# A change to a kernel

A Trainium2 kernel in raw Bass. Each change is traced through the code before it is run; then its result is given, and at the end why.

## The inputs

From the reference program:

~~~python
kernel_name = 'mk_xattn_ffn_d2_seqx_r4_87c2b9'
~~~

The reference program's inputs, by name, type and shape:

~~~text
x: float32 [16, 128, 256]
ctx_1024: float32 [16, 128, 256]
L0_xattn_w_q: float32 [256, 256]
L0_xattn_w_k: float32 [256, 256]
L0_xattn_w_v: float32 [256, 256]
L0_ffn_w12: float32 [8, 1024, 256]
L0_ffn_w3: float32 [8, 256, 512]
L0_ffn_gate_w: float32 [8, 256]
L1_xattn_Wk: float32 [16, 16]
L1_xattn_Wq: float32 [16, 16]
L1_xattn_Wv: float32 [16, 16]
L1_ffn_clip_x: float32 [1]
L1_ffn_clip_down: float32 [1]
L1_ffn_w_gate: float32 [704, 256]
L1_ffn_w_up: float32 [704, 256]
L1_ffn_w_down: float32 [256, 704]
~~~

## The kernel

This version passes the check below. Parts that the changes do not touch are left out, as marked.

~~~python
import concourse.bass as bass
from concourse import mybir
from contextlib import ExitStack
class Tile:
    def __init__(self, t, parity, half):
        self.t, self.p, self.half = t, parity, half
def steps(eng, count, stages, peel=2):
    lead = max(a for a, _ in stages)
    end = (count - lead) // 2 * 2
    def straight(first, last):
        for t in range(first, last):
            for ahead, step in stages:
                if 0 <= t + ahead < count:
                    step(Tile(t + ahead, (t + ahead) % 2, (t + ahead) // 2))
    straight(-lead, peel)
    with eng.Fori(peel // 2, end // 2) as i:
        for p in range(2):
            for ahead, step in stages:
                n = p + ahead
                step(Tile(i * 2 + n, n % 2, i + n // 2))
    straight(end, count)
def each(eng, count, body):
    body(0)
    with eng.Fori(1, count) as i:
        body(i)
def at_least(eng, sem, value):
    if not isinstance(value, int) or value > 0:
        eng.wait_ge(sem, value)
def block_program(nc, x, ctxT, wq0T, wk0T, wv0, experts, gate_wT, wk1, wq1, wv1_blocks,
                  clip_x, clip_down, w_gate, w_up, w_down, out):
    f32, f16, bf16, i32 = mybir.dt.float32, mybir.dt.float16, mybir.dt.bfloat16, mybir.dt.int32
    ALU, ACT, AX = mybir.AluOpType, mybir.ActivationFunctionType, mybir.AxisListType
    REDUCE_MAX = bass.bass_isa.ReduceOp.max
    P = 128
    T, S, D = x.shape
    DC = D // P
    E = gate_wT.shape[1]
    HALF = experts.shape[2]
    H = 2 * HALF * P // (3 * D)
    H2 = 2 * H
    HC = H // P
    TOPK = 2
    YB = 8
    NT = TOPK * T * S // P + E - 1
    DH = wk1.shape[0]
    NH = D // DH
    I = w_gate.shape[0]
    IC = -(-I // P)
    IROWS = [min(P, I - c * P) for c in range(IC)]
    BLK = 512
    NB = T * S // BLK
    EPS = 1e-5
    NEG = -1e30
    QMAX = 127.0
    MAGIC = 1.5 * 2.0 ** 23
    WS = 64.0
    SCALE0 = float(D) ** -0.5
    SCALE1 = float(DH) ** -0.5
    st = ExitStack()
    with st:
        def sb(name, shape, dt=f32):
            return st.enter_context(nc.sbuf_tensor(name, shape, dt))
        def sem(name):
            return st.enter_context(nc.semaphore(name))
        region_w = sb("region_w", [P, E * 2 * HALF])
        region_r = sb("region_r", [P, 6144])
        region_x = sb("region_x", [P, T * D])
        class Carve:
            def __init__(self, region, at=0):
                self.region, self.at = region, at
            def __call__(self, shape, dt=f32):
# ... lines 72 to 84 left out
        xs = sb("xs", [P, T, D])
        stat = sb("stat", [P, T, 6])
# ... lines 87 to 92 left out
        ones = sb("ones", [P, P])
        causal = sb("causal", [P, P])
        below = sb("below", [P, P])
        key8 = sb("key8", [P, T, E])
        tile_no_i = sb("tile_no_i", [P, NT], i32)
        tile_no = sb("tile_no", [P, NT])
        zero_row = sb("zero_row", [P, 2 * D], f16)
        bdv = sb("bdv", [P, P])
        bdq = sb("bdq", [P, P])
        bdq2 = sb("bdq2", [P, 2, P])
        blocks = sb("blocks", [P, P])
        wq1_s = sb("wq1_s", [DH, P])
        wk1_s = sb("wk1_s", [DH, P])
        gwT = sb("gwT", [P, DC, E])
        v1h = sb("v1h", [P, T, NH, DH + 1], f16)
        v1l = sb("v1l", [P, T, NH, DH + 1], f16)
# ... lines 109 to 112 left out
        take = Carve(region_r)
        wqT, wkT, wv, m0 = [take([DC, D]) for _ in range(4)]
        xn, xT, ctT = take([2, D]), take([2, D]), take([2, DC, P])
# ... lines 116 to 120 left out
        take = Carve(region_x)
        raw = take([2, HALF])
        take = Carve(region_x)
        rows = take([T, 2 * D], f16)
        take = Carve(region_w)
        w_high, w_low = take([2 * E, HALF], f16), take([2 * E, HALF], f16)
        def w12_of(w, e, c):
            return w[:, e * 2 + c, 0:H2]
        def w3_of(w, e, c):
            return w[:, e * 2 + c // 2, H2 + c % 2 * D:H2 + (c % 2 + 1) * D]
        take = Carve(region_r)
# ... lines 132 to 134 left out
        take = Carve(region_r)
        sil = take([2, BLK])
        hid = take([2, BLK])
        xgT = take([2, 2 * D], f16)
        hTh, hTl = take([2, BLK], f16), take([2, BLK], f16)
        y_out = take([2, D])
        take = Carve(region_r)
        y_in = take([YB, TOPK, D])
        take = Carve(region_w)
        q1 = take([2, 2, DC, P])
        k1s = take([2, DC, P])
        sc1, pr1 = take([2, 4 * P]), take([2, 4 * P])
        pTh, pTl = take([2, 4 * P], f16), take([2, 4 * P], f16)
        o1 = take([NH, DH])
        nm1 = sb("nm1", [P, 2, 4])
        rc1 = sb("rc1", [P, NH])
        take = Carve(region_r, 1536)
        wraw, wqb = take([2, IC, D]), take([2, IC, D], bf16)
        wdraw = sb("wdraw", [P, DC, I])
        wdqb = sb("wdqb", [P, DC, I], bf16)
        diag = sb("diag", [P, DC, P])
        take = Carve(region_w)
# ... lines 157 to 170 left out
        sig = sb("sig", [P, 4, 2])
# ... lines 172 to 175 left out
        rows_sent = nc.dram_tensor("rows_sent", [NT * P, 2 * D], f16).ap()
        rows_back = nc.dram_tensor("rows_back", [NT * P, D], f32).ap()
        ps = st.enter_context(nc.psum_tensor("ps", [P, 8, 512], f32))
        def bank(n):
            return ps[:, n, :]
# ... lines 181 to 184 left out
        ctx_loaded = [sem("ctx_loaded0"), sem("ctx_loaded1")]
        const_ready = sem("const_ready")
        pool_step = sem("pool_step")
        bd_zero = sem("bd_zero")
        dchain = sem("dchain")
        setup_done = sem("setup_done")
        bdq2_ready = sem("bdq2_ready")
        sig_exp = sem("sig_exp")
        sig_one = sem("sig_one")
        l1q_ready = sem("l1q_ready")
        l1t_done = sem("l1t_done")
        l1t_copied = sem("l1t_copied")
        ln_ve = sem("ln_ve")
# ... lines 198 to 200 left out
        folded, folded_c = sem("folded"), sem("folded_c")
# ... lines 202 to 212 left out
        m_tr, m_trc, m_u, m_s, m_h, m_ht, m_hh, m_hl, m_y, m_yc = [
            sem(n) for n in ("m_tr", "m_trc", "m_u", "m_s", "m_h", "m_ht", "m_hh", "m_hl", "m_y", "m_yc")]
        g_in = [sem(f"g_in{n}") for n in range(YB)]
        c_kin = [sem("c_kin0"), sem("c_kin1")]
        g_one, g_two, g_fin = sem("g_one"), sem("g_two"), sem("g_fin")
        st_done = sem("st_done")
        c_xn, c_tr, c_trc, c_q, c_qc, c_k = [
            sem(n) for n in ("c_xn", "c_tr", "c_trc", "c_q", "c_qc", "c_k")]
        c_s, c_nm, c_sm, c_e, c_t, c_tc, c_tl, c_v, c_fin, c_lk = [
            sem(n) for n in ("c_s", "c_nm", "c_sm", "c_e", "c_t", "c_tc", "c_tl", "c_v", "c_fin", "c_lk")]
        d_z, d_am, d_amr, d_sc, d_lk, d_q, d_qb, d_tr, d_trc = [
            sem(n) for n in ("d_z", "d_am", "d_amr", "d_sc", "d_lk", "d_q", "d_qb", "d_tr", "d_trc")]
        g_p, g_s, g_h, g_am = [sem(n) for n in ("g_p", "g_s", "g_h", "g_am")]
        e_am, e_amr, e_sc, e_a, e_c, e_q, e_y, e_o, e_lk, e_out0, e_out1 = [
# ... lines 227 to 231 left out
        NBD = P // DH
        NW = 2 * IC + DC
        def cols(t):
            return bass.ts(t, P)
        block = st.enter_context(nc.Block())
        @block.sync
        def _(sp):
            x_v = x.rearrange("b s d -> s b d")
            sp.dma_start(xs[:, 0:T // 2, :], x_v[:, 0:T // 2, :]).then_inc(x_loaded, 16)
            sp.dma_start(xs[:, T // 2:T, :], x_v[:, T // 2:T, :]).then_inc(x_loaded, 16)
            for dst, src in ((wqT, wq0T), (wkT, wk0T), (wv, wv0)):
                sp.dma_start(dst, src.rearrange("(c p) h -> p c h", p=P)).then_inc(w_loaded, 16)
            def load_tile(k):
                at_least(sp, a_s, k.t - 1)
                sp.dma_start(ctT[:, k.p, :, :],
                             ctxT[k.t, :, :].rearrange("(c p) s -> p c s", p=P)).then_inc(ctx_loaded[k.p], 16)
                at_least(sp, w_lo, k.t - 1)
                sp.dma_start(raw[:, k.p, :], experts[k.t, :, :]).then_inc(w_in[k.p], 16)
            steps(sp, T, [(2, load_tile)])
            sp.wait_ge(b_rc, T)
            full = I // P
            for n, src in enumerate((w_gate, w_up)):
                sp.dma_start(wraw[:, n, 0:full, :],
                             src[0:full * P, :].rearrange("(c p) d -> p c d", p=P)).then_inc(l1w_loaded, 16)
                sp.dma_start(wraw[0:I - full * P, n, full, :], src[full * P:I, :]).then_inc(l1w_loaded, 16)
            sp.dma_start(wdraw[:, :, :], w_down.rearrange("(c p) i -> p c i", p=P)).then_inc(l1w_loaded, 16)
            def rows_in(k):
                at_least(sp, m_tr, k.t - 1)
                sp.dma_start(xg_in[:, k.p, :], rows_sent[bass.ts(k.t, P), :]).then_inc(m_in[k.p], 16)
            def rows_out(k):
                sp.wait_ge(m_yc, k.t + 1)
                sp.dma_start(rows_back[bass.ts(k.t, P), :], y_out[:, k.p, :]).then_inc(m_back[k.p], 16)
            sp.wait_ge(sent, TOPK * T * 16)
            steps(sp, NT, [(3, rows_in), (0, rows_out)])
            def load_keys(k):
                if isinstance(k.t, int) and k.t == 0:
                    sp.wait_ge(m_y, NT)
                if not isinstance(k.t, int) or k.t >= 2:
                    sp.wait_ge(c_s, (k.t - 1) * 4)
                sp.dma_start(k1s[:, k.p, :, :],
                             ctxT[k.t, :, :].rearrange("(c p) s -> p c s", p=P)).then_inc(c_kin[k.p], 16)
            steps(sp, T, [(2, load_keys)])
            def store(k):
                sp.wait_ge(e_o, k.t + 1)
                sp.dma_start(out[k.t, :, :], oo[:, k.p, :]).then_inc(e_out[k.p], 16)
            steps(sp, T, [(0, store)])
            for p in range(2):
                sp.wait_ge(e_out[p], 16 * (T // 2))
        @block.gpsimd
        def _(pool):
            nc.gpsimd.memset(ident[:, :], 0.0).then_inc(pool_step, 1)
            nc.gpsimd.memset(causal[:, :], 0.0).then_inc(pool_step, 1)
            nc.gpsimd.memset(v1h[:, :, :, DH:DH + 1], 1.0)
            nc.gpsimd.memset(v1l[:, :, :, DH:DH + 1], 0.0)
            nc.gpsimd.memset(zero_row[:, :], 0.0).then_inc(zero_ready, 1)
            nc.gpsimd.memset(ones[:, :], 1.0).then_inc(pool_step, 1)
            for j in range(E):
                nc.gpsimd.memset(key8[:, :, j:j + 1], float(E - j))
# ... lines 290 to 305 left out
            nc.gpsimd.tensor_copy(ident_h[:, :], ident[:, :])
            nc.gpsimd.tensor_copy(ident_b[:, :], ident[:, :]).then_inc(const_ready, 1)
            pool.wait_ge(r_slot, 1)
            pool.wait_ge(zeroed, 16)
            for t in range(T):
                for j in range(TOPK):
# ... lines 312 to 315 left out
            for p in range(2):
                pool.wait_ge(m_back[p], 16 * ((NT + 1 - p) // 2))
            for t in range(T):
                if t >= YB:
                    pool.wait_ge(g_two, t - YB + 1)
                for j in range(TOPK):
                    pool.indirect_dma_start(
                        out=y_in[:, t % YB, j, :], in_=rows_back[:, :], out_offset=None,
                        in_offset=bass.IndirectOffsetOnAxis(ap=slot_i[:, t, j:j + 1], axis=0)
                    ).then_inc(g_in[t % YB], 16)
            pool.wait_ge(d_am, 1)
            nc.gpsimd.partition_all_reduce(am[:, 1:2], am[:, 0:1], P, REDUCE_MAX).then_inc(d_amr, 1)
            pool.wait_ge(e_am, 1)
            nc.gpsimd.partition_all_reduce(am[:, 5:6], am[:, 4:5], P, REDUCE_MAX).then_inc(e_amr, 1)
        @block.tensor
        def _(pe):
            mm = nc.tensor.matmul
            pe.wait_ge(const_ready, 1)
            pe.wait_ge(w_loaded, 48)
            pe.wait_ge(bd_loaded, 16 * 6)
            for m in range(DC):
                for c in range(DC):
                    mm(bank(0)[:, m * D:(m + 1) * D], wqT[:, c, m * P:(m + 1) * P], wkT[:, c, :],
                       start=(c == 0), stop=(c == DC - 1))
            mm(bank(1)[:, 0:P], wq1_s[:, :], wk1_s[:, :], start=True, stop=True).then_inc(folded, 1)
            pe.wait_ge(folded_c, 1)
            def transposes(k):
                pe.wait_ge(a_xn, k.t + 1)
                for c in range(DC):
                    last = nc.tensor.transpose(bank(0)[:, c * P:(c + 1) * P],
                                               xn[:, k.p, c * P:(c + 1) * P], ident[:, :])
                last.then_inc(a_tr, 1)
# ... lines 348 to 363 left out
            def scores(k):
                pe.wait_ge(a_qkc, k.t + 1)
                for c in range(DC):
                    last = mm(bank(6 + k.p)[:, D:D + P], gT[:, k.p, c * P:(c + 1) * P],
                              ctT[:, k.p, c, :], start=(c == 0), stop=(c == DC - 1))
                last.then_inc(a_s, 1)
            def prob_transpose(k):
                pe.wait_ge(a_e, k.t + 1)
                nc.tensor.transpose(bank(6 + k.p)[:, D + P:D + 2 * P], pr[:, k.p, :],
                                    ident[:, :]).then_inc(a_pt, 1)
            def attend(k):
                pe.wait_ge(a_ptc, k.t + 1)
                pe.wait_ge(a_vl, k.t + 1)
                mm(bank(4 + k.p)[:, 0:D], prT[:, k.p, :], v0[:, k.p, :], start=True,
                   stop=True).then_inc(a_o, 1)
            steps(pe, T, [(0, scores), (1, projections), (0, prob_transpose), (2, transposes), (0, attend)])
            pe.wait_ge(a_fin, T)
            def b_transposes(k):
                pe.wait_ge(b_xn, k.t + 1)
                for c in range(DC):
                    last = nc.tensor.transpose(bank(k.p)[:, c * P:(c + 1) * P],
                                               xn[:, k.p, c * P:(c + 1) * P], ident[:, :])
                last.then_inc(b_tr, 1)
            def router(k):
                pe.wait_ge(b_f, k.t + 1)
                at_least(pe, b_rc, k.t - 1)
                for c in range(DC):
                    last = mm(bank(2 + k.p)[:, 0:E], xT[:, k.p, c * P:(c + 1) * P], gwT[:, c, :],
                              start=(c == 0), stop=(c == DC - 1))
                last.then_inc(b_r, 1)
# ... lines 394 to 427 left out
            def m_transposes(k):
                pe.wait_ge(m_in[k.p], (k.half + 1) * 16)
                bk = bank(0).bitcast(f16)
                for c in range(2 * DC):
                    last = nc.tensor.transpose(bk[:, c * P:(c + 1) * P],
                                               xg_in[:, k.p, c * P:(c + 1) * P], ident_h[:, :])
                last.then_inc(m_tr, 1)
            def up(k):
                e = pe.value_load(tile_e[0:1, bass.ts(k.t, 1)], min_val=0, max_val=E - 1)
                pe.wait_ge(m_trc, k.t + 1)
                terms = [(a, w, c) for c in range(DC) for a, w in ((0, w_high), (0, w_low), (DC, w_high))]
                for n in range(2):
                    for m, (a, w, c) in enumerate(terms):
                        last = mm(bank(1 + 2 * k.p + n), xgT[:, k.p, (a + c) * P:(a + c + 1) * P],
                                  w12_of(w, e, c)[:, n * H:(n + 1) * H],
                                  start=(m == 0), stop=(m == len(terms) - 1))
                last.then_inc(m_u, 1)
            def h_transposes(k):
                pe.wait_ge(m_h, k.t + 1)
                for c in range(HC):
                    last = nc.tensor.transpose(bank(5)[:, c * P:(c + 1) * P],
                                               hid[:, k.p, c * P:(c + 1) * P], ident[:, :])
                last.then_inc(m_ht, 1)
            def down(k):
                e = pe.value_load(tile_e[0:1, bass.ts(k.t, 1)], min_val=0, max_val=E - 1)
                pe.wait_ge(m_hl, k.t + 1)
                terms = [(a, w, c) for c in range(HC) for a, w in ((hTh, w_high), (hTh, w_low), (hTl, w_high))]
                for m, (a, w, c) in enumerate(terms):
                    last = mm(bank(6 + k.p)[:, 0:D], a[:, k.p, c * P:(c + 1) * P], w3_of(w, e, c),
                              start=(m == 0), stop=(m == len(terms) - 1))
                last.then_inc(m_y, 1)
            pe.wait_ge(r_slot, 1)
            steps(pe, NT, [(1, up), (2, m_transposes), (0, down), (1, h_transposes)])
            def c_transposes(k):
                pe.wait_ge(c_xn, k.t + 1)
                for c in range(DC):
                    last = nc.tensor.transpose(bank(1)[:, c * P:(c + 1) * P],
                                               xn[:, 0, c * P:(c + 1) * P], ident[:, :])
                last.then_inc(c_tr, 1)
            def c_project(k):
                pe.wait_ge(c_trc, k.t + 1)
                for par in range(2):
                    last = mm(bank(1)[:, par * D:(par + 1) * D], bdq2[:, par, :], xT[:, 0, 0:D],
                              start=True, stop=True)
                last.then_inc(c_q, 1)
            def c_scores(s):
                def step(k):
                    if s == 0:
                        pe.wait_ge(c_qc, k.t + 1)
                        pe.wait_ge(c_kin[k.p], (k.half + 1) * 16)
                    for c in range(DC):
                        for par in range(2):
                            last = mm(bank(4 + s)[:, (2 * c + par) * P:(2 * c + par + 1) * P],
                                      q1[32 * s:32 * s + 32, k.p, par, c, :],
                                      k1s[32 * s:32 * s + 32, k.p, c, :], start=True, stop=True)
                    last.then_inc(c_s, 1)
                return step
            def c_ptrans(s):
                def step(k):
                    pe.wait_ge(c_e, k.t * 4 + (s + 1))
                    for j in range(4):
                        last = nc.tensor.transpose(bank(2 + s % 2)[:, j * P:(j + 1) * P],
                                                   pr1[:, s % 2, j * P:(j + 1) * P], ident[:, :])
                    last.then_inc(c_t, 1)
                return step
            def c_values(s):
                def step(k):
                    pe.wait_ge(c_tl, k.t * 4 + (s + 1))
                    if s == 0:
                        at_least(pe, c_fin, k.t)
                    for c in range(DC):
                        for par in range(2):
                            h = c * NBD + 2 * s + par
                            at = (2 * c + par) * P
                            terms = ((pTh, v1h), (pTh, v1l), (pTl, v1h))
                            for m, (a, v) in enumerate(terms):
                                last = mm(bank(0)[:, h * (DH + 1):(h + 1) * (DH + 1)],
                                          a[:, s % 2, at:at + P], v[:, k.t, h, :],
                                          start=(m == 0), stop=(m == len(terms) - 1))
                    last.then_inc(c_v, 1)
                return step
            pe.wait_ge(st_done, 1)
            stages = []
            for s in range(4):
# ... lines 512 to 519 left out
            def d_transposes(k):
                pe.wait_ge(d_qb, k.t + 1)
                at_least(pe, d_trc, k.t - 1)
                bk = bank(k.p).bitcast(bf16)
                for c in range(DC):
                    last = nc.tensor.transpose(bk[:, c * P:(c + 1) * P], zqb[:, k.p, c * P:(c + 1) * P],
                                               ident_b[:, :])
                last.then_inc(d_tr, 1)
# ... lines 528 to 530 left out
            def gate_up(b):
                for c in range(IC):
                    r = IROWS[c]
                    if c < IC - 1:
                        back = c - 1 if c == IC - 2 else c - 2
                        at_least(pe, g_h, b * IC + back if back > 0 else b * IC)
                    for w in range(2):
                        for dk in range(DC):
                            last = mm(ps[0:r, 2 * (c % 3) + w, :], wguT[:, w, dk, c * P:c * P + r],
                                      zqT[:, dk, bass.ts(b, BLK)], start=(dk == 0), stop=(dk == DC - 1))
                    last.then_inc(g_p, 1)
            each(pe, NB, gate_up)
            pe.wait_ge(g_am, NB * IC)
            def last_down(b):
                pe.wait_ge(e_q, (b + 1) * IC)
                for j in range(BLK // P):
                    at_least(pe, e_f, b * 4 + (j - 1))
                    for c in range(IC):
                        r = IROWS[c]
                        last = mm(bank(6 + j % 2)[:, 0:D], hq[0:r, c, j * P:(j + 1) * P], wdT[0:r, c, :],
                                  start=(c == 0), stop=(c == IC - 1))
                    last.then_inc(e_y, 1)
            each(pe, NB, last_down)
        @block.scalar
        def _(act):
# ... lines 556 to 568 left out
            def roots(n):
                act.wait_ge(ln_ve, n + 1)
                act.activation(root, var_eps, ACT.Sqrt).then_inc(ln_root, 1)
            roots(0)
            def transposed(k):
                act.wait_ge(a_tr, k.t + 1)
                at_least(act, a_qk, k.t - 1)
                act.copy(xT[:, k.p, :], bank(0)[:, 0:D]).then_inc(a_trc, 1)
            def qk_copy(k):
                act.wait_ge(a_qk, k.t + 1)
                act.copy(gT[:, k.p, :], bank(2 + k.p)[:, 0:D]).then_inc(a_qkc, 1)
            def v_copy(k):
                act.wait_ge(a_v, k.t + 1)
                act.copy(v0[:, k.p, :], bank(4 + k.p)[:, 0:D])
                act.copy(v1h[:, k.t, :, 0:DH],
                         bank(4 + k.p)[:, D:2 * D].rearrange("p (h e) -> p h e", e=DH)).then_inc(a_vc, 1)
            def exps(k):
                act.wait_ge(a_sm, k.t + 1)
                act.activation(pr[:, k.p, :], sc[:, k.p, :], ACT.Exp, bias=nmax[:, k.p:k.p + 1],
                               accum_out=psum_row[:, k.p:k.p + 1]).then_inc(a_e, 1)
            def pt_copy(k):
                act.wait_ge(a_pt, k.t + 1)
                act.copy(prT[:, k.p, :], bank(6 + k.p)[:, D + P:D + 2 * P]).then_inc(a_ptc, 1)
            act.wait_ge(const_ready, 1)
            nc.scalar.preload_act_table(ACT.Exp)
            def weights_high(k):
                act.wait_ge(w_in[k.p], (k.half + 1) * 16)
                act.mul(w_high[:, k.t, :], raw[:, k.p, :], WS).then_inc(w_hi, 1)
# ... lines 597 to 600 left out
            def b_high(k):
                act.wait_ge(b_xn, k.t + 1)
                act.copy(rows[:, k.t, 0:D], xn[:, k.p, :]).then_inc(b_hi, 1)
                act.wait_ge(b_tr, k.t + 1)
                at_least(act, b_r, k.t - 1)
                act.copy(xT[:, k.p, 0:D], bank(k.p)[:, 0:D]).then_inc(b_f, 1)
# ... lines 607 to 626 left out
            act.wait_ge(l1t_done, n + 1)
            act.copy(wdrow[:, :], bank(0)[:, 0:D]).then_inc(l1t_copied, 1)
            nc.scalar.preload_act_table(ACT.Silu)
            def m_tcopy(k):
                act.wait_ge(m_tr, k.t + 1)
                act.copy(xgT[:, k.p, :], bank(0).bitcast(f16)[:, 0:2 * D]).then_inc(m_trc, 1)
            def silu(k):
                act.wait_ge(m_u, k.t + 1)
                act.activation(sil[:, k.p, :], bank(1 + 2 * k.p), ACT.Silu, scale=1.0 / WS).then_inc(m_s, 1)
            def high(k):
                act.wait_ge(m_ht, k.t + 1)
                act.copy(hTh[:, k.p, :], bank(5)).then_inc(m_hh, 1)
            steps(act, NT, [(1, silu), (2, m_tcopy), (1, high)])
            roots(2)
            nc.scalar.preload_act_table(ACT.Exp)
            def c_xcopy(k):
                act.wait_ge(c_tr, k.t + 1)
                act.copy(xT[:, 0, 0:D], bank(1)[:, 0:D]).then_inc(c_trc, 1)
            def c_qcopy(k):
                act.wait_ge(c_q, k.t + 1)
                act.copy(q1[:, k.p, :, :, :].rearrange("p a c s -> p (a c s)"), bank(1)).then_inc(c_qc, 1)
            def c_exp(s):
                def step(k):
                    act.wait_ge(c_sm, k.t * 4 + (s + 1))
                    at_least(act, c_t, k.t * 4 + (s - 1))
                    act.activation(pr1[:, s % 2, :], sc1[:, s % 2, :], ACT.Exp).then_inc(c_e, 1)
                return step
            def c_ptcopy(s):
                def step(k):
                    act.wait_ge(c_t, k.t * 4 + (s + 1))
                    act.copy(pTh[:, s % 2, :], bank(2 + s % 2)).then_inc(c_tc, 1)
                return step
            stages = []
# ... lines 660 to 669 left out
            def z_int(k):
                act.wait_ge(d_q, k.t + 1)
                at_least(act, d_tr, k.t - 1)
                act.activation(zqb[:, k.p, :], zqa[:, k.p, :], ACT.Copy, bias=-MAGIC).then_inc(d_qb, 1)
            def z_tcopy(k):
                act.wait_ge(d_tr, k.t + 1)
                act.copy(zqT[:, :, cols(k.t)],
                         bank(k.p).bitcast(bf16)[:, 0:D].rearrange("p (c s) -> p c s", c=DC)).then_inc(d_trc, 1)
            steps(act, T, [(1, z_int), (0, z_tcopy)])
            def gate_silu(b):
                for c in range(IC):
                    r = IROWS[c]
                    act.wait_ge(g_p, b * IC + (c + 1))
                    at_least(act, g_h, b * IC + (c - 1))
                    act.activation(sil_g[0:r, c % 2, :], ps[0:r, 2 * (c % 3), :], ACT.Silu,
                                   scale=gu[0:r, 0, c:c + 1]).then_inc(g_s, 1)
            each(act, NB, gate_silu)
            act.wait_ge(e_sc, 1)
            def hidden_scale(b):
                for c in range(IC):
                    r = IROWS[c]
                    at_least(act, e_q, b * IC + (c - 1))
                    act.activation(hqa[0:r, c % 2, :], hs[0:r, c, bass.ts(b, BLK)], ACT.Copy,
                                   bias=MAGIC, scale=am[0:r, 7:8]).then_inc(e_a, 1)
            each(act, NB, hidden_scale)
        @block.vector
        def _(dve):
            chain = [0]
            def link(ins):
                chain[0] += 1
                ins.then_inc(dchain, 1)
                dve.wait_ge(dchain, chain[0])
            ts, tt, stt = nc.vector.tensor_scalar, nc.vector.tensor_tensor, nc.vector.scalar_tensor_tensor
            dve.wait_ge(const_ready, 1)
            dve.wait_ge(folded, 1)
            link(tt(bdq[:, :], bank(1)[:, 0:P], blocks[:, :], ALU.mult))
            link(nc.vector.memset(bdq2[:, :, :], 0.0))
            for par in range(2):
                v = bdq2[:, par, :].rearrange("p (g a e) -> p g a e", a=2, e=DH)[:, :, par, :]
                u = bdq[:, :].rearrange("p (g a e) -> p g a e", a=2, e=DH)[:, :, par, :]
                last = ts(v, u, SCALE1, None, ALU.mult)
            last.then_inc(bdq2_ready, 1)
            dve.wait_ge(sig_exp, 1)
            link(ts(sig[:, 1, :], sig[:, 0, :], 1.0, None, ALU.add))
            link(nc.vector.reciprocal(sig[:, 2, :], sig[:, 1, :]))
            def statistics(sem_name):
                with dve.Fori(0, T) as t:
                    last = nc.vector.bn_stats(stat[:, t, :], xs[:, t, :])
                    last.then_inc(sem_name, 1)
            def rstds(n, sem_name, count):
                dve.wait_ge(sem_name, count)
                me, mo, ve, vo = stat[:, :, 1], stat[:, :, 4], stat[:, :, 2], stat[:, :, 5]
                link(tt(ln_a, me, mo, ALU.add))
                link(ts(mean, ln_a, 0.5, None, ALU.mult))
                link(tt(ln_b, me, mo, ALU.subtract))
                link(tt(ln_c, ln_b, ln_b, ALU.mult))
                link(tt(ln_a, ve, vo, ALU.add))
                link(ts(ln_b, ln_a, 1.0 / D, EPS, ALU.mult, ALU.add))
                stt(var_eps, ln_c, 0.25, ln_b, ALU.mult, ALU.add).then_inc(ln_ve, 1)
                dve.wait_ge(ln_root, n + 1)
                link(nc.vector.reciprocal(rstd, root))
                link(tt(ln_a, rstd, rstd, ALU.mult))
                link(tt(ln_b, ln_a, var_eps, ALU.mult))
                link(ts(ln_c, ln_b, -0.5, 1.5, ALU.mult, ALU.add))
                link(tt(rstd, rstd, ln_c, ALU.mult))
            def normalise(dst, k):
                return ts(dst, xs[:, k.t, :], mean[:, cols1(k.t)], rstd[:, cols1(k.t)],
                          ALU.subtract, ALU.mult)
            def cols1(t):
                return bass.ts(t, 1)
            dve.wait_ge(x_loaded, 32)
            statistics(st0)
            rstds(0, st0, T)
            def a_norm(k):
                at_least(dve, a_tr, k.t - 1)
                normalise(xn[:, k.p, :], k).then_inc(a_xn, 1)
            def a_mask(k):
                dve.wait_ge(a_s, k.t + 1)
                stt(sc[:, k.p, :], bank(6 + k.p)[:, D:D + P], SCALE0, causal[:, :], ALU.mult,
                    ALU.add).then_inc(a_lk, 1)
                dve.wait_ge(a_lk, k.t + 1)
                nc.vector.tensor_reduce(nmax[:, k.p:k.p + 1], sc[:, k.p, :], axis=AX.X, op=ALU.max,
                                        negate=True).then_inc(a_sm, 1)
            def a_v_low(k):
                dve.wait_ge(a_vc, k.t + 1)
                tt(v1l[:, k.t, :, 0:DH], bank(4 + k.p)[:, D:2 * D].rearrange("p (h e) -> p h e", e=DH),
                   v1h[:, k.t, :, 0:DH], ALU.subtract).then_inc(a_vl, 1)
            def a_finish(k):
                dve.wait_ge(a_o, k.t + 1)
                nc.vector.reciprocal(prcp[:, k.p:k.p + 1], psum_row[:, k.p:k.p + 1]).then_inc(a_f1, 1)
                dve.wait_ge(a_f1, k.t + 1)
                stt(xs[:, k.t, :], bank(4 + k.p)[:, 0:D], prcp[:, k.p:k.p + 1], xs[:, k.t, :],
                    ALU.mult, ALU.add).then_inc(a_f2, 1)
                dve.wait_ge(a_f2, k.t + 1)
                nc.vector.bn_stats(stat[:, k.t, :], xs[:, k.t, :]).then_inc(a_fin, 1)
            def weights_low(k):
                dve.wait_ge(w_hi, k.t + 1)
                stt(w_low[:, k.t, :], raw[:, k.p, :], WS, w_high[:, k.t, :], ALU.mult,
                    ALU.subtract).then_inc(w_lo, 1)
            steps(dve, T, [(0, a_mask), (3, a_norm), (1, a_v_low), (0, a_finish), (0, weights_low)])
            rstds(1, a_fin, T)
            def b_norm(k):
                at_least(dve, b_tr, k.t - 1)
                at_least(dve, b_lo, k.t - 1)
                normalise(xn[:, k.p, :], k).then_inc(b_xn, 1)
            def b_route(k):
                dve.wait_ge(b_r, k.t + 1)
                nc.vector.tensor_copy(rsc[:, k.t, :], bank(2 + k.p)[:, 0:E]).then_inc(b_rc, 1)
            def b_low(k):
                dve.wait_ge(b_hi, k.t + 1)
                tt(rows[:, k.t, D:2 * D], xn[:, k.p, :], rows[:, k.t, 0:D], ALU.subtract).then_inc(b_lo, 1)
            steps(dve, T, [(1, b_norm), (0, b_low), (0, b_route)])
            def wide(v):
                return v.unsqueeze(2).to_broadcast([P, T, E])
# ... lines 784 to 787 left out
            def first_of(scores_ap, top, one):
                link(nc.vector.tensor_reduce(top, scores_ap, axis=AX.X, op=ALU.max))
                link(tt(hit, scores_ap, wide(top), ALU.is_equal))
                link(tt(hit, hit, key8[:, :, :], ALU.mult))
                link(nc.vector.tensor_reduce(pick, hit, axis=AX.X, op=ALU.max))
                link(tt(one, key8[:, :, :], wide(pick), ALU.is_equal))
# ... lines 794 to 803 left out
            def running(a, b, width, axis_slice):
                shift = 1
                while shift < width:
                    nc.vector.tensor_copy(axis_slice(b, 0, shift), axis_slice(a, 0, shift))
                    link(tt(axis_slice(b, shift, width), axis_slice(a, shift, width),
                            axis_slice(a, 0, width - shift), ALU.add))
                    a, b = b, a
                    shift *= 2
                return a, b
# ... lines 813 to 868 left out
            def hidden(k):
                dve.wait_ge(m_s, k.t + 1)
                stt(hid[:, k.p, :], bank(2 + 2 * k.p), 1.0 / WS, sil[:, k.p, :], ALU.mult,
                    ALU.mult).then_inc(m_h, 1)
            def low(k):
                dve.wait_ge(m_hh, k.t + 1)
                tt(hTl[:, k.p, :], bank(5), hTh[:, k.p, :], ALU.subtract).then_inc(m_hl, 1)
            def back(k):
                dve.wait_ge(m_y, k.t + 1)
                at_least(dve, m_back[k.p], k.half * 16)
                ts(y_out[:, k.p, :], bank(6 + k.p)[:, 0:D], 1.0 / WS, None, ALU.mult).then_inc(m_yc, 1)
            steps(dve, NT, [(1, hidden), (0, back), (1, low)])
            for t in range(T):
                p = t % YB
                dve.wait_ge(g_in[p], 32 * (t // YB + 1))
                stt(xs[:, t, :], y_in[:, p, 0, :], rs[:, 6, t:t + 1], xs[:, t, :], ALU.mult,
                    ALU.add).then_inc(g_one, 1)
                dve.wait_ge(g_one, t + 1)
                stt(xs[:, t, :], y_in[:, p, 1, :], rs[:, 7, t:t + 1], xs[:, t, :], ALU.mult,
                    ALU.add).then_inc(g_two, 1)
            dve.wait_ge(g_two, T)
            statistics(st2)
            rstds(2, st2, T)
            nc.vector.memset(rc1[:, :], 0.0).then_inc(st_done, 1)
            def c_norm(k):
                at_least(dve, c_tr, k.t)
                normalise(xn[:, 0, :], k).then_inc(c_xn, 1)
            def c_shift(s):
                def step(k):
                    b4 = bank(4 + s).rearrange("p (h s) -> p h s", h=4)
                    o4 = sc1[:, s % 2, :].rearrange("p (h s) -> p h s", h=4)
                    dve.wait_ge(c_s, k.t * 4 + (s + 1))
                    at_least(dve, c_e, k.t * 4 + (s - 1))
                    nc.vector.tensor_reduce(nm1[:, s % 2, :], b4, axis=AX.X, op=ALU.max,
                                            negate=True).then_inc(c_nm, 1)
                    dve.wait_ge(c_nm, k.t * 4 + (s + 1))
                    tt(o4, b4, nm1[:, s % 2, :].unsqueeze(2).to_broadcast([P, 4, P]),
                       ALU.add).then_inc(c_sm, 1)
                return step
            def c_low(s):
                def step(k):
                    dve.wait_ge(c_tc, k.t * 4 + (s + 1))
                    tt(pTl[:, s % 2, :], bank(2 + s % 2), pTh[:, s % 2, :], ALU.subtract).then_inc(c_tl, 1)
                return step
            def c_finish(k):
                dve.wait_ge(c_v, k.t * 4 + 4)
                o = bank(0)[:, 0:NH * (DH + 1)].rearrange("p (h e) -> p h e", e=DH + 1)
                nc.vector.reciprocal(rc1[:, :], o[:, :, DH]).then_inc(c_f1, 1)
                dve.wait_ge(c_f1, k.t + 1)
                tt(o1[:, :, :], o[:, :, 0:DH], rc1[:, :].unsqueeze(2).to_broadcast([P, NH, DH]),
                   ALU.mult).then_inc(c_f2, 1)
                dve.wait_ge(c_f2, k.t + 1)
                tt(xs[:, k.t, :], xs[:, k.t, :], o1[:, :, :].rearrange("p h e -> p (h e)"),
                   ALU.add).then_inc(c_f3, 1)
                dve.wait_ge(c_f3, k.t + 1)
                nc.vector.bn_stats(stat[:, k.t, :], xs[:, k.t, :]).then_inc(c_fin, 1)
            stages = []
            for s in range(4):
                if s == 0:
                    stages.append((2, c_norm))
                stages.append(((s + 1) // 4, c_low((s + 1) % 4)))
                stages.append(((s + 3) // 4, c_shift((s + 3) % 4)))
            stages.append((0, c_finish))
            steps(dve, T, stages)
            rstds(3, c_fin, T)
            z = region_w[:, 0:T * D].rearrange("p (t d) -> p t d", d=D)
            with dve.Fori(0, T) as t:
                ts(z[:, t, :], xs[:, t, :], mean[:, cols1(t)], rstd[:, cols1(t)], ALU.subtract,
                   ALU.mult).then_inc(d_z, 1)
                dve.wait_ge(d_z, t + 1)
                nc.vector.tensor_reduce(zam[:, cols1(t)], z[:, t, :], axis=AX.X, op=ALU.max,
                                        apply_absolute_value=True).then_inc(d_lk, 1)
            dve.wait_ge(d_lk, T)
            nc.vector.tensor_reduce(am[:, 0:1], zam[:, :], axis=AX.X, op=ALU.max).then_inc(d_am, 1)
            dve.wait_ge(d_amr, 1)
            link(ts(am[:, 2:3], am[:, 1:2], sig[:, 2, 0:1], 1.0 / QMAX, ALU.mult, ALU.mult))
            link(nc.vector.reciprocal(am[:, 3:4], am[:, 2:3]))
            link(ts(gu[:, :, :].rearrange("p w c -> p (w c)"), wsc[:, 0:2 * IC], am[:, 2:3], None, ALU.mult))
            def z_quant(k):
                at_least(dve, d_qb, k.t - 1)
                ts(zqa[:, k.p, :], z[:, k.t, :], am[:, 3:4], MAGIC, ALU.mult, ALU.add).then_inc(d_sc, 1)
                dve.wait_ge(d_sc, k.t + 1)
                ts(zqa[:, k.p, :], zqa[:, k.p, :], MAGIC + QMAX, MAGIC - QMAX - 1.0, ALU.min,
                   ALU.max).then_inc(d_q, 1)
# ... lines 953 to 993 left out
def kernel(**inputs):
# ... lines 995 to 998 left out
    def blocks(w, n):
        d = w.shape[0]
        out = _np.zeros((n * d, n * d), w.dtype)
        for i in range(n):
            out[i * d:(i + 1) * d, i * d:(i + 1) * d] = w.T
        return out
    P = 128
    w12, w3 = _np.asarray(inputs['L0_ffn_w12']), _np.asarray(inputs['L0_ffn_w3'])
    E, H2, D = w12.shape
# ... lines 1008 to 1011 left out
    laid = {
# ... lines 1013 to 1019 left out
        'wk1': _np.tile(inputs['L1_xattn_Wk'], (1, heads)),
        'wq1': _np.tile(inputs['L1_xattn_Wq'], (1, heads)),
# ... lines 1022 to 1030 left out
    for name, value in laid.items():
        a = _np.ascontiguousarray(value)
        arrays[f"in_{name}"] = a
        args.append(nc.dram_tensor(f"in_{name}", a.shape, _mybir.dt.from_np(a.dtype), kind="ExternalInput").ap())
    shape = inputs['x'].shape
    res = nc.dram_tensor("out_x", shape, _mybir.dt.float32, kind="ExternalOutput").ap()
# ... lines 1037 to 1040 left out
~~~

## The check

Each version is built for the chip and then run in the instruction-level simulator with its race detector on. The run must end, and the outputs must be finite and agree with the reference within bounds. A version can fail by a data race, a semaphore race, a deadlock, NaN or inf, wrong values, a read of memory that it has not written, or a refusal by the build. The simulator fills memory that was never written with NaN and refuses most reads of bytes that still belong to an earlier tile. The race detector takes semaphore waits and drains, with what follows from them, as order. Queue order serves between TensorE's matmuls and transposes, except in the row-tile case below; on another engine it does not order a compute instruction's write after an earlier compute instruction's read, whatever the distance. It also counts as data races, when nothing orders them, two engines on one PSUM bank and 32-partition quadrant, reads included; two matmuls from different row tiles of one tiling mode into one bank and quadrant; and two Pool instructions in which different Q7 cores both read or both write the same 16 partitions, the cores being counted from each operand's start partition. A wait on an engine's compute instruction covers its earlier compute instructions. Most reads of SBUF or PSUM bytes last written under another tensor's name are refused, padding included.

## Change 1, to the kernel above

~~~diff
--- before.py
+++ after.py
@@ -56,6 +56,7 @@
     WS = 64.0
     SCALE0 = float(D) ** -0.5
     SCALE1 = float(DH) ** -0.5
+    BIASED = (1, 3)
     st = ExitStack()
     with st:
         def sb(name, shape, dt=f32):
@@ -98,8 +99,8 @@
         tile_no = sb("tile_no", [P, NT])
         zero_row = sb("zero_row", [P, 2 * D], f16)
         bdv = sb("bdv", [P, P])
-        bdq = sb("bdq", [P, P])
-        bdq2 = sb("bdq2", [P, 2, P])
+        bdqs = sb("bdqs", [P, P])
+        parity = sb("parity", [P, 2])
         blocks = sb("blocks", [P, P])
         wq1_s = sb("wq1_s", [DH, P])
         wk1_s = sb("wk1_s", [DH, P])
@@ -141,12 +142,15 @@
         take = Carve(region_r)
         y_in = take([YB, TOPK, D])
         take = Carve(region_w)
-        q1 = take([2, 2, DC, P])
         k1s = take([2, DC, P])
+        qh, ql = take([2, DC, P], f16), take([2, DC, P], f16)
+        kh, kl = take([2, DC, 2, P], f16), take([2, DC, 2, P], f16)
+        khl = take([2, DC, P], f16)
+        vch, vcl = take([2, NH, DH + 1], f16), take([2, NH, DH + 1], f16)
         sc1, pr1 = take([2, 4 * P]), take([2, 4 * P])
         pTh, pTl = take([2, 4 * P], f16), take([2, 4 * P], f16)
         o1 = take([NH, DH])
-        nm1 = sb("nm1", [P, 2, 4])
+        nm1 = sb("nm1", [P, 4, 4])
         rc1 = sb("rc1", [P, NH])
         take = Carve(region_r, 1536)
         wraw, wqb = take([2, IC, D]), take([2, IC, D], bf16)
@@ -188,7 +192,6 @@
         bd_zero = sem("bd_zero")
         dchain = sem("dchain")
         setup_done = sem("setup_done")
-        bdq2_ready = sem("bdq2_ready")
         sig_exp = sem("sig_exp")
         sig_one = sem("sig_one")
         l1q_ready = sem("l1q_ready")
@@ -216,8 +219,8 @@
         c_kin = [sem("c_kin0"), sem("c_kin1")]
         g_one, g_two, g_fin = sem("g_one"), sem("g_two"), sem("g_fin")
         st_done = sem("st_done")
-        c_xn, c_tr, c_trc, c_q, c_qc, c_k = [
-            sem(n) for n in ("c_xn", "c_tr", "c_trc", "c_q", "c_qc", "c_k")]
+        c_xn, c_tr, c_trc, c_q, c_qc, c_ql, c_kh, c_kl, c_k = [
+            sem(n) for n in ("c_xn", "c_tr", "c_trc", "c_q", "c_qc", "c_ql", "c_kh", "c_kl", "c_k")]
         c_s, c_nm, c_sm, c_e, c_t, c_tc, c_tl, c_v, c_fin, c_lk = [
             sem(n) for n in ("c_s", "c_nm", "c_sm", "c_e", "c_t", "c_tc", "c_tl", "c_v", "c_fin", "c_lk")]
         d_z, d_am, d_amr, d_sc, d_lk, d_q, d_qb, d_tr, d_trc = [
@@ -266,8 +269,7 @@
             def load_keys(k):
                 if isinstance(k.t, int) and k.t == 0:
                     sp.wait_ge(m_y, NT)
-                if not isinstance(k.t, int) or k.t >= 2:
-                    sp.wait_ge(c_s, (k.t - 1) * 4)
+                at_least(sp, c_k, k.t - 1)
                 sp.dma_start(k1s[:, k.p, :, :],
                              ctxT[k.t, :, :].rearrange("(c p) s -> p c s", p=P)).then_inc(c_kin[k.p], 16)
             steps(sp, T, [(2, load_keys)])
@@ -323,6 +325,26 @@
                         out=y_in[:, t % YB, j, :], in_=rows_back[:, :], out_offset=None,
                         in_offset=bass.IndirectOffsetOnAxis(ap=slot_i[:, t, j:j + 1], axis=0)
                     ).then_inc(g_in[t % YB], 16)
+            def operands(k):
+                pool.wait_ge(c_kin[k.p], (k.half + 1) * 16)
+                if isinstance(k.t, int) and k.t < 2:
+                    pool.wait_ge(m_y, NT)
+                else:
+                    pool.wait_ge(c_v, (k.t - 1) * 4)
+                nc.gpsimd.tensor_copy(khl[:, 0, :, :], k1s[:, k.p, :, :]).then_inc(c_kh, 1)
+                nc.gpsimd.tensor_copy(vch[:, k.p, :, :], v1h[:, k.t, :, :])
+                nc.gpsimd.tensor_copy(vcl[:, k.p, :, :], v1l[:, k.t, :, :])
+                pool.wait_ge(c_kh, k.t + 1)
+                nc.gpsimd.tensor_tensor(khl[:, 1, :, :], k1s[:, k.p, :, :], khl[:, 0, :, :],
+                                        ALU.subtract).then_inc(c_kl, 1)
+                pool.wait_ge(c_kl, k.t + 1)
+                for n, to in enumerate((kh, kl)):
+                    for par in range(2):
+                        ins = nc.gpsimd.tensor_scalar(to[:, k.p, :, par, :], khl[:, n, :, :],
+                                                      parity[:, par:par + 1], None, ALU.mult)
+                ins.then_inc(c_k, 1)
+            pool.wait_ge(st_done, 1)
+            steps(pool, T, [(0, operands)])
             pool.wait_ge(d_am, 1)
             nc.gpsimd.partition_all_reduce(am[:, 1:2], am[:, 0:1], P, REDUCE_MAX).then_inc(d_amr, 1)
             pool.wait_ge(e_am, 1)
@@ -466,20 +488,20 @@
                 last.then_inc(c_tr, 1)
             def c_project(k):
                 pe.wait_ge(c_trc, k.t + 1)
-                for par in range(2):
-                    last = mm(bank(1)[:, par * D:(par + 1) * D], bdq2[:, par, :], xT[:, 0, 0:D],
-                              start=True, stop=True)
+                last = mm(bank(1)[:, 0:D], bdqs[:, :], xT[:, 0, 0:D], start=True, stop=True)
                 last.then_inc(c_q, 1)
             def c_scores(s):
                 def step(k):
                     if s == 0:
-                        pe.wait_ge(c_qc, k.t + 1)
-                        pe.wait_ge(c_kin[k.p], (k.half + 1) * 16)
+                        pe.wait_ge(c_ql, k.t + 1)
+                        pe.wait_ge(c_k, k.t + 1)
+                    strip = slice(32 * s, 32 * s + 32)
                     for c in range(DC):
-                        for par in range(2):
-                            last = mm(bank(4 + s)[:, (2 * c + par) * P:(2 * c + par + 1) * P],
-                                      q1[32 * s:32 * s + 32, k.p, par, c, :],
-                                      k1s[32 * s:32 * s + 32, k.p, c, :], start=True, stop=True)
+                        terms = ((qh, kh), (qh, kl), (ql, kh))
+                        for m, (a, b) in enumerate(terms):
+                            last = mm(bank(4 + s)[:, 2 * c * P:(2 * c + 2) * P], a[strip, k.p, c, :],
+                                      b[strip, k.p, c, :, :].rearrange("p a s -> p (a s)"),
+                                      start=(m == 0), stop=(m == len(terms) - 1))
                     last.then_inc(c_s, 1)
                 return step
             def c_ptrans(s):
@@ -499,10 +521,10 @@
                         for par in range(2):
                             h = c * NBD + 2 * s + par
                             at = (2 * c + par) * P
-                            terms = ((pTh, v1h), (pTh, v1l), (pTl, v1h))
+                            terms = ((pTh, vch), (pTh, vcl), (pTl, vch))
                             for m, (a, v) in enumerate(terms):
                                 last = mm(bank(0)[:, h * (DH + 1):(h + 1) * (DH + 1)],
-                                          a[:, s % 2, at:at + P], v[:, k.t, h, :],
+                                          a[:, s % 2, at:at + P], v[:, k.p, h, :],
                                           start=(m == 0), stop=(m == len(terms) - 1))
                     last.then_inc(c_v, 1)
                 return step
@@ -644,12 +666,19 @@
                 act.copy(xT[:, 0, 0:D], bank(1)[:, 0:D]).then_inc(c_trc, 1)
             def c_qcopy(k):
                 act.wait_ge(c_q, k.t + 1)
-                act.copy(q1[:, k.p, :, :, :].rearrange("p a c s -> p (a c s)"), bank(1)).then_inc(c_qc, 1)
+                act.copy(qh[:, k.p, :, :].rearrange("p c s -> p (c s)"), bank(1)[:, 0:D]).then_inc(c_qc, 1)
             def c_exp(s):
                 def step(k):
                     act.wait_ge(c_sm, k.t * 4 + (s + 1))
                     at_least(act, c_t, k.t * 4 + (s - 1))
-                    act.activation(pr1[:, s % 2, :], sc1[:, s % 2, :], ACT.Exp).then_inc(c_e, 1)
+                    if s in BIASED:
+                        for j in range(4):
+                            last = act.activation(pr1[:, s % 2, j * P:(j + 1) * P],
+                                                  bank(4 + s)[:, j * P:(j + 1) * P], ACT.Exp,
+                                                  bias=nm1[:, s, j:j + 1])
+                    else:
+                        last = act.activation(pr1[:, s % 2, :], sc1[:, s % 2, :], ACT.Exp)
+                    last.then_inc(c_e, 1)
                 return step
             def c_ptcopy(s):
                 def step(k):
@@ -700,22 +729,11 @@
                 ins.then_inc(dchain, 1)
                 dve.wait_ge(dchain, chain[0])
             ts, tt, stt = nc.vector.tensor_scalar, nc.vector.tensor_tensor, nc.vector.scalar_tensor_tensor
-            dve.wait_ge(const_ready, 1)
-            dve.wait_ge(folded, 1)
-            link(tt(bdq[:, :], bank(1)[:, 0:P], blocks[:, :], ALU.mult))
-            link(nc.vector.memset(bdq2[:, :, :], 0.0))
-            for par in range(2):
-                v = bdq2[:, par, :].rearrange("p (g a e) -> p g a e", a=2, e=DH)[:, :, par, :]
-                u = bdq[:, :].rearrange("p (g a e) -> p g a e", a=2, e=DH)[:, :, par, :]
-                last = ts(v, u, SCALE1, None, ALU.mult)
-            last.then_inc(bdq2_ready, 1)
-            dve.wait_ge(sig_exp, 1)
-            link(ts(sig[:, 1, :], sig[:, 0, :], 1.0, None, ALU.add))
-            link(nc.vector.reciprocal(sig[:, 2, :], sig[:, 1, :]))
             def statistics(sem_name):
-                with dve.Fori(0, T) as t:
-                    last = nc.vector.bn_stats(stat[:, t, :], xs[:, t, :])
-                    last.then_inc(sem_name, 1)
+                with dve.Fori(0, T // 4) as q:
+                    for i in range(4):
+                        t = q * 4 + i
+                        nc.vector.bn_stats(stat[:, t, :], xs[:, t, :]).then_inc(sem_name, 1)
             def rstds(n, sem_name, count):
                 dve.wait_ge(sem_name, count)
                 me, mo, ve, vo = stat[:, :, 1], stat[:, :, 4], stat[:, :, 2], stat[:, :, 5]
@@ -739,6 +757,15 @@
                 return bass.ts(t, 1)
             dve.wait_ge(x_loaded, 32)
             statistics(st0)
+            dve.wait_ge(const_ready, 1)
+            dve.wait_ge(folded, 1)
+            stt(bdqs[:, :], bank(1)[:, 0:P], SCALE1, blocks[:, :], ALU.mult, ALU.mult)
+            nc.vector.tensor_reduce(parity[:, :],
+                                    blocks[:, :].rearrange("p (g a e) -> p a g e", a=2, e=DH)[:, :, :, 0],
+                                    axis=AX.X, op=ALU.max)
+            dve.wait_ge(sig_exp, 1)
+            link(ts(sig[:, 1, :], sig[:, 0, :], 1.0, None, ALU.add))
+            link(nc.vector.reciprocal(sig[:, 2, :], sig[:, 1, :]))
             rstds(0, st0, T)
             def a_norm(k):
                 at_least(dve, a_tr, k.t - 1)
@@ -898,11 +925,17 @@
                     b4 = bank(4 + s).rearrange("p (h s) -> p h s", h=4)
                     o4 = sc1[:, s % 2, :].rearrange("p (h s) -> p h s", h=4)
                     dve.wait_ge(c_s, k.t * 4 + (s + 1))
+                    if s in BIASED:
+                        at_least(dve, c_e, k.t * 4 + (s - 3))
+                        nc.vector.tensor_reduce(nm1[:, s, :], b4, axis=AX.X, op=ALU.max,
+                                                negate=True).then_inc(c_sm, 1)
+                        return
                     at_least(dve, c_e, k.t * 4 + (s - 1))
-                    nc.vector.tensor_reduce(nm1[:, s % 2, :], b4, axis=AX.X, op=ALU.max,
+                    nc.vector.tensor_reduce(nm1[:, s, :], b4, axis=AX.X, op=ALU.max,
                                             negate=True).then_inc(c_nm, 1)
-                    dve.wait_ge(c_nm, k.t * 4 + (s + 1))
-                    tt(o4, b4, nm1[:, s % 2, :].unsqueeze(2).to_broadcast([P, 4, P]),
+                    shifted = [g for g in range(4) if g not in BIASED]
+                    dve.wait_ge(c_nm, k.t * len(shifted) + (shifted.index(s) + 1))
+                    tt(o4, b4, nm1[:, s, :].unsqueeze(2).to_broadcast([P, 4, P]),
                        ALU.add).then_inc(c_sm, 1)
                 return step
             def c_low(s):
@@ -910,6 +943,10 @@
                     dve.wait_ge(c_tc, k.t * 4 + (s + 1))
                     tt(pTl[:, s % 2, :], bank(2 + s % 2), pTh[:, s % 2, :], ALU.subtract).then_inc(c_tl, 1)
                 return step
+            def c_qlow(k):
+                dve.wait_ge(c_qc, k.t + 1)
+                tt(ql[:, k.p, :, :].rearrange("p c s -> p (c s)"), bank(1)[:, 0:D],
+                   qh[:, k.p, :, :].rearrange("p c s -> p (c s)"), ALU.subtract).then_inc(c_ql, 1)
             def c_finish(k):
                 dve.wait_ge(c_v, k.t * 4 + 4)
                 o = bank(0)[:, 0:NH * (DH + 1)].rearrange("p (h e) -> p h e", e=DH + 1)
@@ -928,6 +965,8 @@
                     stages.append((2, c_norm))
                 stages.append(((s + 1) // 4, c_low((s + 1) % 4)))
                 stages.append(((s + 3) // 4, c_shift((s + 3) % 4)))
+                if s == 3:
+                    stages.append((2, c_qlow))
             stages.append((0, c_finish))
             steps(dve, T, stages)
             rstds(3, c_fin, T)
~~~

### Trace

1. Hunks in order.
 - `BIASED = (1, 3)` is a new constant.
 - `bdq`/`bdq2` become `bdqs [P, P]` and `parity [P, 2]`.
 - The `region_w` carve drops `q1` and adds `qh, ql, kh, kl, khl, vch, vcl`. `nm1` grows to `[P, 4, 4]`.
 - `bdq2_ready` goes; `c_ql, c_kh, c_kl` arrive.
 - `load_keys` waits on `c_k` instead of `c_s`.
 - Pool gains `operands`, with `st_done` first.
 - PE: `c_project` is one matmul into bank 1; `c_scores` uses three f16 terms into bank 4+s; `c_values` reads `vch`/`vcl`.
 - ACT: `c_qcopy` writes `qh`; `c_exp` for s = 1, 3 reads bank 4+s with a bias.
 - DVE: setup moves after `statistics(st0)`, which is unrolled by 4; `c_shift` splits by `BIASED`; `c_qlow` is added at ahead 2.

2. Carve and legality. `region_w` holds `E * 2 * HALF` words per partition, enough for all expert weights in two f16 halves. The new tiles are a few hundred words each, so the growth is small. Pool touches only SBUF (`k1s`, `khl`, `v1h`, `v1l`, `parity`), and the Trainium skill's ban on PSUM for GpSimd is respected. `nm1[:, s, j:j+1]` is a `[P, 1]` bias, which ACTIVATE takes. Nothing is illegal here.

3. Setup. `stt(bdqs, bank(1)[:, 0:P], SCALE1, blocks)` follows `folded`, and DVE also waits `const_ready` before it, so `blocks` is ready. `parity` is the maximum over g of `blocks` at columns (g, a, 0), so a row gets 1 for its own head parity. Masking k by rows replaces masking q by rows, so the scores are the same sums. Neither write is linked, but the next `link` on `sig` waits on a later DVE instruction and so covers both. No printed line waits on the removed `bdq2_ready`. `c_project` reads `bdqs` after `c_trc`, which follows `c_xn` from DVE. Ordered.

4. Bank 1. For tile t+2, the readers are `c_xcopy`, `c_qcopy`, then `c_qlow` after `c_qc`. Could `c_transposes` of t+3 overwrite it while `c_qlow` reads? It waits `c_xn >= t+4`, and `c_norm(t+3)` is issued on DVE after `c_qlow(t+2)`. A wait on that instruction covers the earlier one. Closed.

5. Scores bank. In bank 4+s, group c = 0 finishes all three terms before c = 1 starts, so clearing the bits harms nothing. Strips s use different banks, so row tiles do not collide. The new ACT read of banks 5 and 7 must finish before the next `c_scores(s)`. PE's stage list is left out; `c_ptrans(s)` waits `c_e` up to that exp, but its place relative to the next scores cannot be seen.

6. Shift counts. `c_nm` gets two increments per tile, with waits 2t+1 for s = 0 and 2t+2 for s = 2. This matches the DVE order 3(t), 0, 1, 2 of t+1. `nm1[:, 1]` is rewritten at t after `c_e >= 4t-2`, which is exp 1 of t-1. `nm1[:, 3]` is rewritten after `c_e >= 4t`, which is exp 3 of t-1. `sc1[0]` at s = 2 waits 4t+1 (exp 0), and at s = 0 waits 4t-1 (exp 2 of t-1). All match.

7. Pool double buffers. `kh`, `kl`, `vch`, `vcl` use `k.p`. At t = 2 the wait is `c_v >= 4`, so values 3 of tile 0 is complete, and scores of tile 0 precede it through their data. `k1s` is reloaded for t after `c_k >= t-1`, so operands of t-2 are done. At t = 0 and 1 `m_y >= NT` frees the expert weights. `v1h` and `v1l` were filled in the first phase: PE waited on `a_vl`, and `m_y` follows. Fine.

8. `khl` has no `k.p` index. Its two planes are n = 0 and n = 1, shared by all tiles. Does each write wait for the previous tile's reads? Plane 1 is written after `pool.wait_ge(c_kh, k.t + 1)`, a wait on this tile's copy, which covers all earlier Pool compute instructions. Plane 0 is written by `tensor_copy(khl[:, 0, :, :], ...)`, before that wait. Its preceding reads in tile t-1 are the `tensor_tensor` and the two `tensor_scalar` with n = 0.

9. Middle trip for plane 0, t = 2. The wait is `c_v >= 4`, values 3 of tile 0. That needs `c_low(3)` of tile 0, which on DVE follows `c_shift(0)` of tile 1 (stages `(1, c_shift(0))` then `(0, c_low(3))`). That shift waits `c_s` for tile 1, and `c_scores(0)` of tile 1 waits `c_k >= 2`, so operands of tile 1 have finished. The same chain holds for every t >= 2, the last included.

10. First trips, t = 0 then t = 1. Tile 0 ends with four `tensor_scalar`, the last incrementing `c_k` to 1. Pool does not wait on it. Tile 1 waits `c_kin[1] >= 16`; `load_keys(1)` has `at_least(sp, c_k, 0)`, which issues nothing, so that DMA says nothing of tile 0's operands. Then, since `k.t < 2`, it waits `m_y >= NT`, met long before. So the tile 1 copy into `khl[:, 0]` follows tile 0's `tensor_scalar` reads of `khl[:, 0]` with only Pool queue order between them.

11. Does queue order suffice? The check says that off TensorE it does not order a write after an earlier read, whatever the distance. The waits inside tile 0 (`c_kh >= 1`, `c_kl >= 1`) come before the `tensor_scalar` reads and so do not cover them. The `tensor_tensor` read is covered by `c_kl >= 1`; the two n = 0 `tensor_scalar` reads are not. The Trainium skill's GPSIMD page also says completion does not hold back the next Pool instruction, though on silicon each core works through its own 16 partitions in sequence. Under the detector this is an unordered write after read.

12. Remaining places. `c_qlow` sits before `c_finish` on DVE and needs `c_project(t+2)`; a cycle would require PE to place that after a wait on `c_fin`, and those lines are left out. Pool's `c_v >= 4(t-1)` needs only operands up to t-1, so no printed cycle appears. `statistics` issues the same T increments if T divides by 4.

13. Weighing. The `khl[:, 0]` pair at tiles 0 and 1 is unordered on every schedule, since no printed wait between them covers tile 0's products. The unseen PE stage order is only a possible further fault. Values would probably be right, but the detector is expected to report a data race on `khl` first.

Verdict before the run: it fails with a data race (chance of passing: 8 in 100).

### Result

The version failed with a data race.

~~~text
RaceCondition: Single-core race (core 0)
WRITE(region_w) without proper synchronization with prior op READ(region_w) which is Pool instruction #98, but this WRITE is only synchronized with Pool instructions through #96.
Prior Instruction I-492 :  PL TensorScalarPtr out=[dt.float16@region_w_set+2176:[[49152, 128], [256, 2], [1, 128]]] in=[dt.float16@region_w_set+4096:[[49152, 128], [1, 256]], dt.float32@parity_set+1:[[2, 128], [1, 1]]] op0=AluOpType.mult reverse0=False op1=AluOpType.bypass reverse1=False apply_transpose=False is_tensor_scalar_addr=False is_scalar_tensor_tensor=False is_tensor_tensor_scan=False negate_second_output=False 
Current Instruction I-497 :  PL TensorCopy wait:S[m_y]>=39 out=[dt.float16@region_w_set+4096:[[49152, 128], [1, 256]]] in=[dt.float32@region_w_set+256:[[24576, 128], [1, 256]]]  update:S[c_kh]++1
~~~

## Why change 1 failed

Another version passed the same check. Against the failing version:

~~~diff
--- before.py
+++ after.py
@@ -145,7 +145,7 @@
         k1s = take([2, DC, P])
         qh, ql = take([2, DC, P], f16), take([2, DC, P], f16)
         kh, kl = take([2, DC, 2, P], f16), take([2, DC, 2, P], f16)
-        khl = take([2, DC, P], f16)
+        khl = [take([2, DC, P], f16) for _ in range(2)]
         vch, vcl = take([2, NH, DH + 1], f16), take([2, NH, DH + 1], f16)
         sc1, pr1 = take([2, 4 * P]), take([2, 4 * P])
         pTh, pTl = take([2, 4 * P], f16), take([2, 4 * P], f16)
@@ -331,17 +331,21 @@
                     pool.wait_ge(m_y, NT)
                 else:
                     pool.wait_ge(c_v, (k.t - 1) * 4)
-                nc.gpsimd.tensor_copy(khl[:, 0, :, :], k1s[:, k.p, :, :]).then_inc(c_kh, 1)
+                at_least(pool, c_k, k.t - 1)
+                nc.gpsimd.tensor_tensor(khl[k.p][:, 0, :, :], k1s[:, k.p, :, :],
+                                        ones[:, :].unsqueeze(1).to_broadcast([P, DC, P]),
+                                        ALU.mult).then_inc(c_kh, 1)
                 nc.gpsimd.tensor_copy(vch[:, k.p, :, :], v1h[:, k.t, :, :])
                 nc.gpsimd.tensor_copy(vcl[:, k.p, :, :], v1l[:, k.t, :, :])
                 pool.wait_ge(c_kh, k.t + 1)
-                nc.gpsimd.tensor_tensor(khl[:, 1, :, :], k1s[:, k.p, :, :], khl[:, 0, :, :],
+                nc.gpsimd.tensor_tensor(khl[k.p][:, 1, :, :], k1s[:, k.p, :, :], khl[k.p][:, 0, :, :],
                                         ALU.subtract).then_inc(c_kl, 1)
                 pool.wait_ge(c_kl, k.t + 1)
                 for n, to in enumerate((kh, kl)):
                     for par in range(2):
-                        ins = nc.gpsimd.tensor_scalar(to[:, k.p, :, par, :], khl[:, n, :, :],
-                                                      parity[:, par:par + 1], None, ALU.mult)
+                        ins = nc.gpsimd.tensor_tensor(
+                            to[:, k.p, :, par, :], khl[k.p][:, n, :, :],
+                            parity[:, par:par + 1].unsqueeze(2).to_broadcast([P, DC, P]), ALU.mult)
                 ins.then_inc(c_k, 1)
             pool.wait_ge(st_done, 1)
             steps(pool, T, [(0, operands)])
~~~

Pool's `operands` keeps one `khl` for all tiles. Tile 0 ends with four `tensor_scalar`; the two with n = 0 read `khl[:, 0]`. I-492 is the second: it uses `parity` at +1, reads at 4096 and writes `kh` at 2176, which is 2048 + 128. Tile 1 starts with I-497, the `tensor_copy` into 4096 from `k1s` at +256, that is `k1s[:, 1]`.

Between them Pool takes only `c_kin[1]` and `m_y`, neither of which depends on tile 0's products. Its last own wait, `c_kl >= 1`, covers the subtract, #96. So #98 is uncovered, as the message says. The deciding rule is the check's: queue order off TensorE does not order a write after an earlier read.

The repair gives each parity its own `khl` and adds `at_least(pool, c_k, k.t - 1)`, so `khl[k.p]` is rewritten only after tile t-2's products. For the reported pair, tiles 0 and 1, the separate buffers alone remove the fault, since at t = 1 the added wait issues nothing; from t = 2 the wait states directly that tile t-2's products are done, which the order that step 9 found through `c_v` implies. The changes of `tensor_copy` and `tensor_scalar` to `tensor_tensor` add no order.

A chip would likely not be harmed: these operands start at partition 0, and by the Trainium skill's GPSIMD page each core starts the next instruction only after finishing its share of the previous one. The overwritten bytes belong to that same core.

The trace in hindsight. Steps 8 to 11 decided it, and step 10 named the exact trips: tile 0's n = 0 products, then tile 1's copy, with `m_y` already met. The message confirms that `c_kl >= 1` covers the subtract but not the products. Step 9's chain for t >= 2 recounts correctly through `c_shift(0)` and `c_k >= 2`. Steps 5 and 12 left the PE stage order open because it is left out; the passing version's shown diff touches no PE lines, so its pass clears that order in the simulator. The step 12 doubt on T divisible by 4 is settled likewise.

To carry over. When work moved onto Pool reuses a scratch buffer every tile without a parity index, check the first trips, where waits are skipped or already met: a wait or an explicit drain must cover the last reads of the previous tile before the buffer is rewritten.
